# A change to a kernel

A Trainium2 kernel in Tile. Each change is traced through the code before it is run; then its result is given, and at the end why.

## The inputs

The reference program's inputs, by name, type and shape:

~~~text
x: float32 [4, 256, 256]
ctx_2048: float32 [4, 64, 256]
itok_BxS_0_1023: int32 [4, 256]
L0_xattn_ln_w: float32 [256]
L0_xattn_ln_b: float32 [256]
L0_xattn_wq: float32 [2048, 256]
L0_xattn_wq_scale: float32 []
L0_xattn_q_in_scale: float32 [256]
L0_xattn_wqx: float32 [2048, 256]
L0_xattn_wqx_scale: float32 []
L0_xattn_qx_in_scale: float32 [256]
L0_xattn_wk: float32 [1024, 256]
L0_xattn_wk_scale: float32 []
L0_xattn_k_in_scale: float32 [256]
L0_xattn_wv: float32 [1024, 256]
L0_xattn_wv_scale: float32 []
L0_xattn_v_in_scale: float32 [256]
L0_xattn_w_kv_x: float32 [2048, 256]
L0_xattn_qln_w: float32 [128]
L0_xattn_qln_b: float32 [128]
L0_xattn_kln_w: float32 [128]
L0_xattn_kln_b: float32 [128]
L0_xattn_qxln_w: float32 [128]
L0_xattn_qxln_b: float32 [128]
L0_xattn_kxln_w: float32 [128]
L0_xattn_kxln_b: float32 [128]
L0_xattn_wproj: float32 [256, 4096]
L0_xattn_proj_w_scale: float32 []
L0_xattn_proj_in_scale: float32 []
L0_xattn_proj_smooth: float32 [4096]
L0_ffn_gate_weight: float32 [32, 256]
L0_ffn_gate_up_proj: float32 [32, 192, 256]
L0_ffn_down_proj: float32 [32, 256, 96]
L0_ffn_similarity: float32 [32, 32]
L1_xattn_W_kvc: float32 [256, 64]
L1_xattn_W_dq: float32 [256, 96]
L1_xattn_W_uq: float32 [96, 2048]
L1_xattn_W_qr: float32 [96, 1024]
L1_xattn_W_uk: float32 [64, 2048]
L1_xattn_W_kr: float32 [64, 64]
L1_xattn_W_uv: float32 [64, 2048]
L1_xattn_W_o: float32 [2048, 256]
L1_ffn_wq_gate: int32 [704, 256]
L1_ffn_s_gate: float32 [704]
L1_ffn_wq_up: int32 [704, 256]
L1_ffn_s_up: float32 [704]
L1_ffn_wq_down: int32 [256, 704]
L1_ffn_s_down: float32 [256]
~~~

## The kernel

This version passes the check below. Parts that the changes do not touch are left out, as marked.

~~~python
import math
from contextlib import ExitStack
import concourse.bass as bass
from concourse import mybir
from concourse.masks import make_identity
F32 = mybir.dt.float32
F32R = mybir.dt.float32r
BF16 = mybir.dt.bfloat16
U16 = mybir.dt.uint16
U32 = mybir.dt.uint32
I32 = mybir.dt.int32
AF = mybir.ActivationFunctionType
# ... lines 13 to 15 left out
P = 128
B, S, H = 4, 256, 256
SC = 64
NT = B * S // P
KC = H // P
EPS = 1e-5
NH, D = 16, 128
# ... lines 23 to 27 left out
KVC, QC, R = 64, 96, 64
# ... lines 29 to 32 left out
COLS = {}
_at = 0
for _name, _n in (
    ("ln_w", 2), ("ln_b", 2), ("in_scale", 8),
    ("qln_w", 1), ("qln_b", 1), ("kln_w", 1), ("kln_b", 1),
    ("qxln_w", 1), ("qxln_b", 1), ("kxln_w", 1), ("kxln_b", 1),
    ("smooth", 32), ("s_gate", HC), ("s_up", HC),
    ("ws", 4), ("proj_in", 1), ("proj_w", 1),
):
    COLS[_name] = (_at, _n)
    _at += _n
NCOL = _at
def build(tc, ctx, t, out):
    nc = tc.nc
    const = ctx.enter_context(tc.tile_pool(name="const", bufs=1))
    small = ctx.enter_context(tc.tile_pool(name="small", bufs=3))
    ln = ctx.enter_context(tc.tile_pool(name="ln", bufs=2))
    psum = ctx.enter_context(tc.tile_pool(name="psum", bufs=8, space=PSUM))
    def bank(name):
        return psum.tile([P, 512], F32, tag="bank", name=name)
    xs = const.tile([P, NT, H], F32, name="xs")
    for n in range(NT):
        nc.sync.dma_start(xs[:, n, :], t["x"][n * P : (n + 1) * P, :])
    cols = const.tile([P, NCOL], F32, name="cols")
    nc.sync.dma_start(cols[:], t["cols"])
    ctxT = const.tile([P, KC, B * SC], F32, name="ctxT")
    nc.sync.dma_start(ctxT[:], t["ctxT"].rearrange("(k p) n -> p k n", p=P))
    def col(name, i=0, rows=P):
        at = COLS[name][0] + i
        return cols[:rows, at : at + 1]
    ident = const.tile([P, P], F32, name="ident")
    make_identity(nc, ident[:])
    mhalf = const.tile([P, 16], F32, name="mhalf")
    nc.gpsimd.memset(mhalf[:], -0.5)
# ... lines 67 to 72 left out
    def rstd_of(dst, var, name):
        n = var.shape[-1]
        ve = small.tile([P, n], F32, tag="ve", name=f"ve_{name}")
        nc.vector.tensor_scalar(ve[:], var, EPS, None, ALU.add)
        nc.gpsimd.tensor_tensor(dst, ve[:], mhalf[:, :n], ALU.pow)
    def layer_norm(dst, src, name):
        st = small.tile([P, 6], F32, tag="ln_st", name=f"ln_st_{name}")
        nc.vector.bn_stats(st[:], src)
        mv = small.tile([P, 2], F32, tag="ln_mv", name=f"ln_mv_{name}")
        nc.vector.bn_aggr(mv[:], st[:])
        rs = small.tile([P, 1], F32, tag="ln_rs", name=f"ln_rs_{name}")
        rstd_of(rs[:], mv[:, 1:2], name)
        nc.vector.tensor_scalar(dst, src, mv[:, 0:1], rs[:], ALU.subtract, ALU.mult)
    def transposed_rows(dst, name):
        for m in range(NT // 2):
            ps = bank(f"ps_{name}_{m}")
            psv = ps[:].rearrange("p (n k s) -> p n k s", n=2, k=KC)
            for i in range(2):
                n = 2 * m + i
                xn = ln.tile([P, H], F32, tag="xn", name=f"xn_{name}_{n}")
                layer_norm(xn[:], xs[:, n, :], f"{name}_{n}")
                for k in range(KC):
                    nc.tensor.transpose(psv[:, i, k, :], xn[:, k * P : (k + 1) * P], ident[:])
            dv = dst[:, :, 2 * m * P : (2 * m + 2) * P].rearrange("p k (n s) -> p n k s", n=2)
            for i in range(2):
                if i == 0:
                    nc.vector.tensor_copy(dv[:, i], psv[:, i])
                else:
                    nc.scalar.copy(dv[:, i], psv[:, i])
    def fp8_round(pool, dst, yb, shape, name):
        nc.vector.tensor_scalar(yb, yb, FP8_MAX, -FP8_MAX, ALU.min, ALU.max)
        cb = pool.tile([P, *shape], BF16, tag="fp8_c", bufs=2, name=f"fp8_c_{name}")
        nc.vector.tensor_scalar(cb[:].bitcast(U16), yb.bitcast(U16), 0x7F80, None, ALU.bitwise_and)
        nc.vector.tensor_scalar(cb[:], cb[:], 2.0**-6, 1.5 * 2.0**4, ALU.max, ALU.mult)
        nc.vector.tensor_tensor(yb, yb, cb[:], ALU.add)
        nc.gpsimd.tensor_tensor(dst, yb, cb[:], ALU.subtract)
    def softmax_rows(dst, src, scale, name):
        mx = small.tile([P, 8], F32, tag="sr_mx", name=f"sr_mx_{name}")
        nc.vector.tensor_reduce(mx[:], src, AX.X, ALU.max)
        nc.vector.tensor_tensor(dst, src, mx[:].unsqueeze(2).to_broadcast([P, 8, SC]), ALU.subtract)
        nc.scalar.activation(dst, dst, AF.Exp, scale=scale)
        sm = small.tile([P, 8], F32, tag="sr_sm", name=f"sr_sm_{name}")
        nc.vector.tensor_reduce(sm[:], dst, AX.X, ALU.add)
        nc.vector.reciprocal(sm[:], sm[:])
        nc.gpsimd.tensor_tensor(dst, dst, sm[:].unsqueeze(2).to_broadcast([P, 8, SC]), ALU.mult)
    with ExitStack() as l0:
        one = l0.enter_context(tc.tile_pool(name="l0one", bufs=1))
        wraw = l0.enter_context(tc.tile_pool(name="l0raw", bufs=2))
        wpool = l0.enter_context(tc.tile_pool(name="l0w", bufs=1))
        unit = l0.enter_context(tc.tile_pool(name="l0unit", bufs=2))
        stage = l0.enter_context(tc.tile_pool(name="l0stage", bufs=3))
        quant = l0.enter_context(tc.tile_pool(name="l0quant", bufs=2))
        prob = l0.enter_context(tc.tile_pool(name="l0prob", bufs=2))
# ... lines 126 to 131 stand in the diff
            cols[:, COLS["in_scale"][0] : COLS["in_scale"][0] + 8].rearrange("p (j k) -> p j k", k=KC),
            cols[:, COLS["ws"][0] : COLS["ws"][0] + 4].unsqueeze(2).to_broadcast([P, 4, KC]),
            ALU.mult,
        )
        r_sm = one.tile([P, 32], F32, name="r_sm")
        nc.vector.reciprocal(r_sm[:], cols[:, COLS["smooth"][0] : COLS["smooth"][0] + 32])
        pscale = one.tile([P, 1], F32, name="pscale")
        nc.vector.tensor_tensor(pscale[:], col("proj_in"), col("proj_w"), ALU.mult)
        qaff = one.tile([P, 4], F32, name="qaff")
        for i, name in enumerate(("qln_w", "qln_b", "qxln_w", "qxln_b")):
            nc.vector.tensor_scalar(qaff[:, i : i + 1], col(name), isd, None, ALU.mult)
        def halves(dst, src, j, name):
            for k in range(src.shape[1]):
                if j is None:
                    nc.scalar.copy(dst[:, k, 0, :], src[:, k, :])
                    nc.gpsimd.tensor_tensor(dst[:, k, 1, :], src[:, k, :], dst[:, k, 0, :].bitcast(F32), ALU.subtract)
                else:
                    nc.scalar.mul(dst[:, k, 0, :], src[:, k, :], sw[:, j, k : k + 1])
                    nc.vector.scalar_tensor_tensor(
# ... lines 151 to 161 stand in the diff
                at = (j * NH + 4 * c) * D
                nc.sync.dma_start(w[:], t["wproj"][at : at + 4 * D, :].rearrange("(h p) n -> p h n", p=P))
# ... lines 164 to 170 stand in the diff
        def output_weights(c):
            w = wpool.tile([P, 8, 2, H], F32R, tag="wp", name=f"wp2_{c}")
            for j in range(2):
# ... lines 174 to 224 stand in the diff
                cut = slice(h * D, (h + 1) * D)
                nc.scalar.activation(
                    qn[:, cut], src[:, cut], AF.Identity,
# ... lines 228 to 274 stand in the diff
                c, b = self.c, self.b
                name = f"{c}_{b}_{i}"
# ... lines 277 to 283 stand in the diff
                            nc.tensor.matmul(
                                dst, xq[:, j, k, tok], wt[:, k, m, :],
# ... lines 286 to 303 stand in the diff
                ps = []
                for i in range(2):
                    name = f"{self.name}_{g}_{i}"
                    sc = bank(f"ps_s_{name}")
                    for h in range(2):
                        nc.tensor.matmul(
                            sc[:, h * S : (h + 1) * S], self.qT[:, 2 * g + h, i * P : (i + 1) * P], self.kT[:, g, :],
                            start=True, stop=True,
                        )
                    nc.vector.tensor_reduce(
                        mx[:, 2 * i : 2 * i + 2], sc[:].rearrange("p (h s) -> p h s", h=2), AX.X, ALU.max, negate=True
                    )
                    p = prob.tile([P, 2, S], F32, tag="p", bufs=5, name=f"p_{name}")
                    ps.append(p)
                    for h in range(2):
                        at = slice(2 * i + h, 2 * i + h + 1)
                        nc.scalar.activation(
                            p[:, h, :], sc[:, h * S : (h + 1) * S], AF.Exp, bias=mx[:, at], accum_out=sm[:, at]
                        )
                rc = small.tile([P, 4], F32, tag="rc", name=f"rc_{self.name}_{g}")
                nc.vector.reciprocal(rc[:], sm[:])
                for i in range(2):
                    for h in range(2):
                        at = slice(2 * i + h, 2 * i + h + 1)
                        nc.gpsimd.tensor_scalar(ps[i][:, h, :], ps[i][:, h, :], rc[:, at], 1.0, ALU.mult, ALU.mult)
                self.ps[g] = ps
            def weighted(self, g):
                c, b, name = self.c, self.b, f"{self.name}_{g}"
                if self.cats[0] is None:
                    self.cats[0] = quant.tile([P, 4, S], BF16, tag="fp8_y", bufs=3, name=f"cat_{c}_{b}_0")
                ps = self.ps.pop(g)
                pT = prob.tile([P, 2, 2, S], F32, tag="pT", bufs=2, name=f"pT_{name}")
                for i in range(2):
                    pt = bank(f"ps_pt_{name}_{i}")
                    for m in range(2):
                        for h in range(2):
                            at = (2 * m + h) * P
                            nc.tensor.transpose(pt[:, at : at + P], ps[i][:, h, m * P : (m + 1) * P], ident[:])
                    nc.scalar.copy(
                        pT[:, :, :, i * P : (i + 1) * P], pt[:].rearrange("p (m h s) -> p m h s", m=2, h=2)
                    )
                self.pT = pT
            def gather(self, g):
                c, b = self.c, self.b
                o = bank(f"ps_o_{self.name}_{g}")
                for m in range(2):
                    nc.tensor.matmul(
                        o[:], self.v[:, m, g * D : (g + 1) * D], self.pT[:, m].rearrange("p h s -> p (h s)"),
                        start=(m == 0), stop=(m == 1),
                    )
                for h in range(2):
# ... lines 355 to 361 stand in the diff
                for i in range(2):
# ... lines 363 to 369 stand in the diff
            def cross_transpose(self):
                pt = bank(f"ps_xt_{self.name}")
                ptv = pt[:].rearrange("p (g s) -> p g s", g=2)
                for i in range(2):
                    for g in range(2):
                        at = 4 * i + 2 * g
                        nc.tensor.transpose(
                            ptv[:, g, i * P : (i + 1) * P], self.px[:, at : at + 2, :].rearrange("p h s -> p (h s)"), ident[:]
# ... lines 378 to 384 stand in the diff
                for g in range(2):
# ... lines 386 to 392 stand in the diff
                    for h in range(2):
                        hh = 2 * g + h
# ... lines 395 to 461 stand in the diff
    NK = B * SC
    def load(pool, name, shape, dtype=F32):
        a = pool.tile(shape, dtype, name=f"w_{name}")
        src = t[name]
        if len(shape) == 3:
            src = src.rearrange("(k p) n -> p k n", p=P)
        nc.sync.dma_start(a[:], src)
        return a
    mk = keep.tile([QC, B, NH, SC], F32, name="mk")
    vo = keep.tile([P, B, NP, H], F32, name="vo")
    krblk = keep.tile([P, B, 2, SC], F32, name="krblk")
    bad = keep.tile([P, NT, SC], F32, name="bad")
    with ExitStack() as l0:
        one = l0.enter_context(tc.tile_pool(name="moe1", bufs=1))
        work = l0.enter_context(tc.tile_pool(name="moe", bufs=3))
        wts = l0.enter_context(tc.tile_pool(name="moew", bufs=3))
        early = l0.enter_context(ExitStack())
        set1 = early.enter_context(tc.tile_pool(name="l1set", bufs=1))
        set2 = early.enter_context(tc.tile_pool(name="l1setw", bufs=2))
        w_kvc, w_uk = load(set1, "W_kvc2", [P, KC, 2 * KVC]), load(set1, "W_uk", [KVC, NH * D])
        w_uqT = load(set1, "W_uqT", [P, NH, QC])
        w_kr, w_krs = load(set1, "W_kr", [KVC, P]), load(set1, "W_krs", [KVC, P])
        cos, sin = load(keep, "cos", [P, S]), load(keep, "sin", [P, S])
        w_uvT, w_o = load(set1, "W_uvT2", [P, NH, 2 * KVC]), load(set1, "W_o", [P, NH, H])
        sel = one.tile([3 * NE, EC, P], BF16, name="sel")
        nc.sync.dma_start(sel[:], t["sel"].rearrange("e (c p) -> e c p", p=P))
        segi = load(keep, "seg", [P, NT], I32)
        identb = one.tile([P, P], BF16, name="identb")
        nc.vector.tensor_copy(identb[:], ident[:])
        offd = one.tile([P, P], F32, name="offd")
        nc.vector.tensor_scalar(offd[:], ident[:], -1.0, 1.0, ALU.mult, ALU.add)
        nc.vector.tensor_tensor(simb[:], simb[:], offd[:], ALU.mult)
        nc.vector.tensor_tensor(simb[:], simb[:], ident[:], ALU.add)
        iota = one.tile([P, NE], F32, name="iota")
        nc.gpsimd.iota(iota[:], [[1, NE]], base=0, channel_multiplier=0, allow_small_or_imprecise_dtypes=True)
        xT = one.tile([P, KC, B * S], F32, name="moe_xT")
        transposed_rows(xT, "m")
        ps = bank("ps_router")
        lg = ps[:, : NT * NE].rearrange("p (n e) -> p n e", n=NT)
        for n in range(NT):
            for k in range(KC):
                nc.tensor.matmul(
                    lg[:, n, :], xT[:, k, n * P : (n + 1) * P], gateT[:, k, :], start=(k == 0), stop=(k == KC - 1)
                )
        pr = one.tile([P, NT, NE], F32, name="pr")
        m8 = one.tile([P, NT], F32, name="m8")
        nc.vector.tensor_reduce(m8[:], lg, AX.X, ALU.max)
        nc.vector.tensor_tensor(pr[:], lg, m8[:].unsqueeze(2).to_broadcast([P, NT, NE]), ALU.subtract)
        nc.scalar.activation(pr[:], pr[:], AF.Exp)
        nc.vector.tensor_reduce(m8[:], pr[:], AX.X, ALU.add)
        nc.vector.reciprocal(m8[:], m8[:])
        nc.vector.tensor_tensor(pr[:], pr[:], m8[:].unsqueeze(2).to_broadcast([P, NT, NE]), ALU.mult)
        tv = one.tile([P, NT, TOPK], F32, name="tv")
        ti = one.tile([P, NT, TOPK], U32, name="ti")
# ... lines 516 to 518 left out
        tif = one.tile([P, NT * TOPK], F32, name="tif")
        nc.vector.tensor_copy(tif[:], ti[:].rearrange("p n k -> p (n k)"))
        oh = one.tile([P, NT, TOPK, NE], F32, name="oh")
        ohv = oh[:].rearrange("p n k e -> p (n k) e")
        nc.vector.tensor_tensor(
            ohv,
            tif[:].unsqueeze(2).to_broadcast([P, NT * TOPK, NE]),
            iota[:].unsqueeze(1).to_broadcast([P, NT * TOPK, NE]),
            ALU.is_equal,
        )
        wt = one.tile([P, NT, TOPK], F32, name="wt")
        nc.vector.tensor_reduce(m8[:], tv[:], AX.X, ALU.add)
        nc.vector.tensor_scalar(m8[:], m8[:], 1e-12, None, ALU.max)
        nc.vector.reciprocal(m8[:], m8[:])
        nc.vector.tensor_tensor(wt[:], tv[:], m8[:].unsqueeze(2).to_broadcast([P, NT, TOPK]), ALU.mult)
        cand = one.tile([P, NT, NSEL, NSEL], F32, name="cand")
        for m in range(2):
            pt = bank(f"ps_oh_{m}")
# ... lines 537 to 541 left out
            ohT = work.tile([P, 512], F32, tag="ohT", bufs=2, name=f"ohT_{m}")
            nc.scalar.copy(ohT[:], pt[:])
            rows = bank(f"ps_sim_{m}")
            for i in range(4):
                n = 4 * m + i
                cut = slice(i * P, (i + 1) * P)
                nc.tensor.matmul(rows[:, cut], ohT[:, cut], simb[:], start=True, stop=True)
                pd = work.tile([P, NSEL, NSEL, NE], F32, tag="pd", bufs=2, name=f"pd_{n}")
                nc.vector.tensor_tensor(
                    pd[:],
                    rows[:, cut].rearrange("p (j e) -> p j e", j=NSEL).unsqueeze(2).to_broadcast([P, NSEL, NSEL, NE]),
                    oh[:, n, :NSEL, :].unsqueeze(1).to_broadcast([P, NSEL, NSEL, NE]),
                    ALU.mult,
                )
                nc.vector.tensor_reduce(cand[:, n], pd[:], AX.X, ALU.add)
        cv = cand[:].rearrange("p n j i -> p (n j) i")
        NJ = NT * NSEL
        best = one.tile([P, NJ], F32, name="best")
        nc.vector.tensor_reduce(best[:], cv, AX.X, ALU.max)
        eq = one.tile([P, NJ, NSEL], F32, name="eq")
        nc.vector.tensor_tensor(eq[:], cv, best[:].unsqueeze(2).to_broadcast([P, NJ, NSEL]), ALU.is_equal)
        left = one.tile([P, NJ], F32, name="left")
        nc.vector.tensor_scalar(left[:], eq[:, :, 0], -1.0, 1.0, ALU.mult, ALU.add)
        for i in range(1, NSEL):
            nc.vector.tensor_tensor(eq[:, :, i], eq[:, :, i], left[:], ALU.mult)
            if i < NSEL - 1:
                nc.vector.tensor_tensor(left[:], left[:], eq[:, :, i], ALU.subtract)
        wu = one.tile([P, NJ], F32, name="wu")
        wuv = wu[:].rearrange("p (n j) -> p n j", n=NT)
        nc.vector.tensor_scalar(wu[:], best[:], THRESHOLD, None, ALU.is_ge)
        nc.vector.tensor_tensor(wuv, wuv, wt[:, :, NSEL:], ALU.mult)
        nc.vector.tensor_tensor(wt[:, :, NSEL:], wt[:, :, NSEL:], wuv, ALU.subtract)
        nc.vector.tensor_tensor(eq[:], eq[:], wu[:].unsqueeze(2).to_broadcast([P, NJ, NSEL]), ALU.mult)
        gain = one.tile([P, NT, NSEL], F32, name="gain")
        nc.vector.tensor_reduce(gain[:], eq[:].rearrange("p (n j) i -> p n i j", n=NT), AX.X, ALU.add)
        nc.vector.tensor_tensor(wt[:, :, :NSEL], wt[:, :, :NSEL], gain[:], ALU.add)
        nc.vector.tensor_tensor(
            ohv, ohv, wt[:].rearrange("p n k -> p (n k)").unsqueeze(2).to_broadcast([P, NT * TOPK, NE]), ALU.mult
        )
        cw = one.tile([P, NT, NE], F32, name="cw")
        nc.vector.tensor_reduce(cw[:], oh[:].rearrange("p n k e -> p n e k"), AX.X, ALU.add)
        ps = bank("ps_kvc")
        for k in range(KC):
            nc.tensor.matmul(ps[:, :NK], w_kvc[:, k, :], ctxT[:, k, :], start=(k == 0), stop=(k == KC - 1))
        kvT = set1.tile([KVC, NK], F32, name="kvT")
        nc.scalar.copy(kvT[:], ps[:KVC, :NK])
        kvblk = set1.tile([P, B, 2, SC], F32, name="kvblk")
        nc.gpsimd.memset(kvblk[:], 0.0)
        for i in range(2):
            rows = slice(i * KVC, (i + 1) * KVC)
            nc.scalar.copy(kvblk[rows, :, i, :], ps[rows, :NK].rearrange("p (b s) -> p b s", b=B))
        def key_pair(m):
            ps = bank(f"ps_kn_{m}")
            for i in range(2):
                h = 2 * m + i
                nc.tensor.matmul(
                    ps[:, i * NK : (i + 1) * NK], w_uk[:, h * D : (h + 1) * D], kvT[:], start=True, stop=True
                )
            kn = set2.tile([P, 2, NK], F32, tag="kn", bufs=3, name=f"l1kn_{m}")
            nc.scalar.copy(kn[:].rearrange("p h s -> p (h s)"), ps[:])
# ... lines 602 to 642 left out
        ps = bank("ps_kr")
# ... lines 644 to 647 left out
        for dst, tab, at in ((kr, cos, 0), (kr2, sin, NK)):
# ... lines 649 to 657 left out
        for i in range(2):
            rows = slice(i * R, (i + 1) * R)
# ... lines 660 to 692 left out
            pt = psum.tile([P, 512], BF16, tag="bank", name=f"ps_cw_{m}")
# ... lines 694 to 725 left out
        for half in range(2):
# ... lines 727 to 737 left out
            for m in range(2):
                xb = xs[:, 4 * half + 2 * m : 4 * half + 2 * m + 2, :].rearrange("p n d -> p (n d)")
                nc.vector.tensor_tensor(xb, ys[m][:], xb, ALU.add)
    late = ctx.enter_context(tc.tile_pool(name="late", bufs=1))
    with ExitStack() as l1:
        one = l1.enter_context(tc.tile_pool(name="l1one", bufs=1))
# ... lines 744 to 747 left out
        for half in range(2):
# ... lines 749 to 753 left out
        def rotated(b, hg):
# ... lines 755 to 757 left out
            for wt, tab, dst in ((w_qr, cos, qr), (w_qrs, sin, qr2)):
                ps = bank(f"ps_qr_{b}_{hg}")
                for i in range(2):
                    at = (2 * hg + i) * P
# ... lines 762 to 772 left out
        def scores(b, i, hh, qrs):
            mine = slice(i * P, (i + 1) * P)
            sc = bank(f"ps_ls_{b}_{i}_{hh}")
            nc.tensor.matmul(
                sc[:], qcT[:, (2 * b + i) * P : (2 * b + i + 1) * P],
                mk[:, b, 8 * hh : 8 * hh + 8, :].rearrange("p h s -> p (h s)"), start=True, stop=False,
            )
            for j in range(4):
                nc.tensor.matmul(
                    sc[:, j * P : (j + 1) * P], qrs[2 * hh + j // 2][:, j % 2, mine],
                    krblk[:, b].rearrange("p i s -> p (i s)"), start=False, stop=(j == 3),
                )
            p = work.tile([P, 8, SC], F32, tag="p", bufs=4, name=f"l1p_{b}_{i}_{hh}")
            nc.vector.tensor_tensor(
                p[:], sc[:].rearrange("p (h s) -> p h s", h=8),
                bad[:, 2 * b + i, :].unsqueeze(1).to_broadcast([P, 8, SC]), ALU.add,
            )
            softmax_rows(p[:], p[:], 1.0, f"l1_{b}_{i}_{hh}")
            return p
        def weighted(b, i, ps_):
            y = bank(f"ps_ly_{b}_{i}")
            for hh, p in enumerate(ps_):
                pt = bank(f"ps_lt_{b}_{i}_{hh}")
                for j in range(4):
                    nc.tensor.transpose(
                        pt[:, j * P : (j + 1) * P], p[:, 2 * j : 2 * j + 2, :].rearrange("p h s -> p (h s)"), ident[:]
                    )
                pT = work.tile([P, 4, P], F32, tag="pT", bufs=3, name=f"l1pT_{b}_{i}_{hh}")
                nc.scalar.copy(pT[:].rearrange("p j s -> p (j s)"), pt[:])
                for j in range(4):
                    nc.tensor.matmul(
                        y[:, :H], pT[:, j, :], vo[:, b, 4 * hh + j, :],
                        start=(hh == 0 and j == 0), stop=(hh == 1 and j == 3),
                    )
            n = 2 * b + i
            nc.vector.tensor_tensor(xs[:, n, :], y[:, :H], xs[:, n, :], ALU.add)
        waiting = []
        qrs = [rotated(0, hg) for hg in range(4)]
        for b in range(B):
            for i in range(2):
# ... lines 813 to 815 left out
                if waiting:
                    weighted(*waiting.pop())
                waiting.append((b, i, ps_))
        weighted(*waiting.pop())
    with ExitStack() as l1:
        one = l1.enter_context(tc.tile_pool(name="ffn1", bufs=1))
        work = l1.enter_context(tc.tile_pool(name="ffn", bufs=2))
        def less_zero_point(name, shape):
            qi = late.tile(shape, I32, name=f"i_{name}")
            wf = one.tile(shape, F32, name=f"w_{name}")
            rows = t[name].shape[0]
# ... lines 827 to 841 left out
        for half in range(2):
# ... lines 843 to 857 left out
        for half, hT in enumerate(hidden):
# ... lines 859 to 870 left out
def _layout(inputs):
# ... lines 872 to 900 left out
    half = R // 2
# ... lines 902 to 952 left out
~~~

## The check

Each version is built for the chip and then run in the instruction-level simulator with its race detector on. The run must end, and the outputs must be finite and agree with the reference within bounds. A version can fail by a data race, a semaphore race, a deadlock, NaN or inf, wrong values, a read of memory that it has not written, or a refusal by the build. The simulator fills memory that was never written with NaN and refuses most reads of bytes that still belong to an earlier tile. Tile gives a tile its slot at its first write; tiles of one tag take their slots in the order in which the code first writes them, while other ready work may be reordered; a deadlock over slots is found when the kernel is built. The race detector takes semaphore waits and drains, with what follows from them, as order. Queue order serves between TensorE's matmuls and transposes, except in the row-tile case below; on another engine it does not order a compute instruction's write after an earlier compute instruction's read, whatever the distance. It also counts as data races, when nothing orders them, two engines on one PSUM bank and 32-partition quadrant, reads included; two matmuls from different row tiles of one tiling mode into one bank and quadrant; and two Pool instructions in which different Q7 cores both read or both write the same 16 partitions, the cores being counted from each operand's start partition. A wait on an engine's compute instruction covers its earlier compute instructions. Most reads of SBUF or PSUM bytes last written under another tensor's name are refused, padding included.

## Change 1, to the kernel above

~~~diff
--- before.py
+++ after.py
@@ -126,6 +126,14 @@
         isd = 1.0 / math.sqrt(D)
         r_in = one.tile([P, 8], F32, name="r_in")
         nc.vector.reciprocal(r_in[:], cols[:, COLS["in_scale"][0] : COLS["in_scale"][0] + 8])
+        w_in = one.tile([P, 8], F32, name="w_in")
+        b_in = one.tile([P, 8], F32, name="b_in")
+        for dst, name in ((w_in, "ln_w"), (b_in, "ln_b")):
+            at = COLS[name][0]
+            nc.vector.tensor_tensor(
+                dst[:].rearrange("p (j k) -> p j k", k=KC), r_in[:].rearrange("p (j k) -> p j k", k=KC),
+                cols[:, at : at + KC].unsqueeze(1).to_broadcast([P, 4, KC]), ALU.mult,
+            )
         sw = one.tile([P, 4, KC], F32, name="sw")
         nc.vector.tensor_tensor(
             sw[:],
@@ -151,11 +159,13 @@
                         dst[:, k, 1, :], src[:, k, :], sw[:, j, k : k + 1], dst[:, k, 0, :].bitcast(F32), ALU.mult, ALU.subtract
                     )
         raws = {}
+        def load_raw(c, name, wide):
+            w = wraw.tile([P, KC, wide], F32, tag=f"raw{wide}", bufs=2 if wide == 512 else 3, name=f"{name}_{c}")
+            nc.sync.dma_start(w[:], t[name][:, c * wide : (c + 1) * wide].rearrange("(k p) n -> p k n", p=P))
+            raws[c, name] = w
         def load_weights(c):
-            for name, wide in (("wq", 512), ("wqx", 512), ("wk", 256), ("wv", 256), ("wkx", 256), ("wvx", 256)):
-                w = wraw.tile([P, KC, wide], F32, tag=f"raw{wide}", name=f"{name}_{c}")
-                nc.sync.dma_start(w[:], t[name][:, c * wide : (c + 1) * wide].rearrange("(k p) n -> p k n", p=P))
-                raws[c, name] = w
+            for name, wide in (("wq", 512), ("wk", 256), ("wv", 256), ("wqx", 512)):
+                load_raw(c, name, wide)
         def load_output(c):
             for j in range(2):
                 w = wraw.tile([P, 4, H], F32, tag="raw512", name=f"wp_{c}_{j}")
@@ -164,7 +174,7 @@
                 raws[c, "wp", j] = w
         def weights(c):
             w = {}
-            for j, (name, wide) in enumerate((("wq", 512), ("wqx", 512), ("wk", 256), ("wv", 256))):
+            for j, name, wide in ((0, "wq", 512), (2, "wk", 256), (3, "wv", 256), (1, "wqx", 512)):
                 w[name] = wpool.tile([P, KC, 2, wide], F32R, tag=name, name=f"{name}2_{c}")
                 halves(w[name], raws.pop((c, name)), j, f"{name}_{c}")
             return w
@@ -174,51 +184,52 @@
                 halves(w[:, 4 * j : 4 * j + 4], raws.pop((c, "wp", j)), None, f"wp_{c}_{j}")
             return w
         xq = one.tile([P, 4, KC, B * S], F32R, name="xq")
-        def quantize(b):
+        def normed_twice(dst, src, name):
+            st = small.tile([P, 6], F32, tag="ln_st", name=f"ln_st_{name}")
+            nc.vector.bn_stats(st[:], src)
+            mv = small.tile([P, 2], F32, tag="ln_mv", name=f"ln_mv_{name}")
+            nc.vector.bn_aggr(mv[:], st[:])
+            ve = small.tile([P, 1], F32, tag="ve", name=f"ve_{name}")
+            nc.vector.tensor_scalar(ve[:], mv[:, 1:2], 1.0 + EPS, EPS * EPS, ALU.mult, ALU.add)
+            rs = small.tile([P, 1], F32, tag="ln_rs", name=f"ln_rs_{name}")
+            nc.gpsimd.tensor_tensor(rs[:], ve[:], mhalf[:, :1], ALU.pow)
+            nc.vector.tensor_scalar(dst, src, mv[:, 0:1], rs[:], ALU.subtract, ALU.mult)
+        def rows(b):
             ps = bank(f"ps_ln_{b}")
             psv = ps[:].rearrange("p (k n s) -> p k n s", k=KC, n=2)
             for i in range(2):
                 n = 2 * b + i
                 xn = ln.tile([P, H], F32, tag="xn", name=f"xn_a_{n}")
-                layer_norm(xn[:], xs[:, n, :], f"a_{n}")
-                layer_norm(xn[:], xn[:], f"a2_{n}")
+                normed_twice(xn[:], xs[:, n, :], f"a_{n}")
                 for k in range(KC):
                     nc.tensor.transpose(psv[:, k, i, :], xn[:, k * P : (k + 1) * P], ident[:])
-            lnT = ln.tile([P, KC, S], F32, tag="lnT", name=f"lnT_{b}")
-            for k in range(KC):
-                nc.vector.tensor_scalar(
-                    lnT[:, k, :], ps[:, k * S : (k + 1) * S], col("ln_w", k), col("ln_b", k), ALU.mult, ALU.add
-                )
-            for half in range(2):
-                yb = quant.tile([P, 2, KC, S], BF16, tag="fp8_y", bufs=3, name=f"xy_{b}_{half}")
-                for i in range(2):
-                    for k in range(KC):
-                        j = (2 * half + i) * KC + k
-                        nc.scalar.mul(yb[:, i, k, :], lnT[:, k, :], r_in[:, j : j + 1])
-                fp8_round(
-                    quant,
-                    xq[:, 2 * half : 2 * half + 2, :, b * S : (b + 1) * S],
-                    yb[:],
-                    [2, KC, S],
-                    f"x_{b}_{half}",
-                )
-        def head_norms(st, n, name):
-            sm = small.tile([P, n], F32, tag="hn_sm", name=f"hn_sm_{name}")
-            nc.gpsimd.tensor_tensor(sm[:], st[:, :, 1], st[:, :, 4], ALU.add)
+            return ps
+        def quantize(b, half, ps):
+            yb = quant.tile([P, 2, KC, S], BF16, tag="fp8_y", bufs=3, name=f"xy_{b}_{half}")
+            for i in range(2):
+                for k in range(KC):
+                    j = (2 * half + i) * KC + k
+                    nc.scalar.activation(
+                        yb[:, i, k, :], ps[:, k * S : (k + 1) * S], AF.Identity,
+                        bias=b_in[:, j : j + 1], scale=w_in[:, j : j + 1],
+                    )
+            fp8_round(quant, xq[:, 2 * half : 2 * half + 2, :, b * S : (b + 1) * S], yb[:], [2, KC, S], f"x_{b}_{half}")
+        def head_norms(st, n, cuts, name):
+            ms = small.tile([P, n, 2], F32, tag="hn_ms", name=f"hn_ms_{name}")
+            nc.vector.tensor_tensor(ms[:], st[:, :, 1:3], st[:, :, 4:6], ALU.add)
             df = small.tile([P, n], F32, tag="hn_df", name=f"hn_df_{name}")
-            nc.gpsimd.tensor_tensor(df[:], st[:, :, 1], st[:, :, 4], ALU.subtract)
-            m2 = small.tile([P, n], F32, tag="hn_m2", name=f"hn_m2_{name}")
-            nc.gpsimd.tensor_tensor(m2[:], st[:, :, 2], st[:, :, 5], ALU.add)
-            nc.gpsimd.tensor_tensor(df[:], df[:], df[:], ALU.mult)
+            nc.vector.tensor_tensor(df[:], st[:, :, 1], st[:, :, 4], ALU.subtract)
+            nc.vector.scalar_tensor_tensor(df[:], df[:], D / 4.0, df[:], ALU.mult, ALU.mult)
             var = small.tile([P, n], F32, tag="hn_var", name=f"hn_var_{name}")
-            nc.vector.scalar_tensor_tensor(var[:], df[:], D / 4.0, m2[:], ALU.mult, ALU.add)
+            nc.vector.tensor_tensor(var[:], df[:], ms[:, :, 1], ALU.add)
             nc.vector.tensor_scalar(var[:], var[:], 1.0 / D, EPS, ALU.mult, ALU.add)
             rs = small.tile([P, n], F32, tag="hn_rs", name=f"hn_rs_{name}")
-            nc.gpsimd.tensor_tensor(rs[:], var[:], mhalf[:, :n], ALU.pow)
             nb = small.tile([P, n], F32, tag="hn_nb", name=f"hn_nb_{name}")
-            nc.vector.scalar_tensor_tensor(nb[:], sm[:], -0.5, rs[:], ALU.mult, ALU.mult)
+            for a, z in cuts:
+                nc.gpsimd.tensor_tensor(rs[:, a:z], var[:, a:z], mhalf[:, a:z], ALU.pow)
+                nc.vector.scalar_tensor_tensor(nb[:, a:z], ms[:, a:z, 0], -0.5, rs[:, a:z], ALU.mult, ALU.mult)
             return rs, nb
-        def normed_transpose(dst, src, nh, rs, nb, at, w, b, name):
+        def normed_transpose(dst, src, nh, rs, nb, at, w, b, name, split=None):
             qn = stage.tile([P, 4 * D], F32, tag="qn", name=f"qn_{name}")
             ps = bank(f"ps_t_{name}")
             for h in range(nh):
@@ -228,47 +239,52 @@
                     bias=nb[:, at + h : at + h + 1], scale=rs[:, at + h : at + h + 1],
                 )
                 nc.tensor.transpose(ps[:, cut], qn[:, cut], ident[:])
-            nc.vector.tensor_scalar(
-                dst, ps[:, : nh * D].rearrange("p (h s) -> p h s", h=nh), w, b, ALU.mult, ALU.add
-            )
+            if split is None:
+                made = ps[:, : nh * D].rearrange("p (h s) -> p h s", h=nh)
+            else:
+                made = ps[:, : nh * D].rearrange("p (m g s) -> p m g s", m=split[0], g=split[1])
+            nc.vector.tensor_scalar(dst, made, w, b, ALU.mult, ALU.add)
         ctx2 = one.tile([P, KC, B, 2, SC], F32, name="ctx2")
         for i in range(2):
             nc.gpsimd.tensor_copy(ctx2[:, :, :, i, :], ctxT[:].rearrange("p k (b s) -> p k b s", b=B))
+        kxs = one.tile([P, 4, 2, B * SC], F32, name="kxs")
+        vxs = one.tile([P, 4, B, 256], F32, name="vxs")
         def context(c):
             wkx, wvx = raws.pop((c, "wkx")), raws.pop((c, "wvx"))
-            kxT = unit.tile([P, 2, B * SC], F32, tag="kxT", name=f"kxT_{c}")
+            ps = bank(f"ps_kx_{c}")
             for m in range(2):
-                ps = bank(f"ps_kx_{c}_{m}")
                 for k in range(KC):
                     nc.tensor.matmul(
-                        ps[:, :256], ctxT[:, k, m * P : (m + 1) * P], wkx[:, k, :], start=(k == 0), stop=(k == KC - 1)
-                    )
-                st = small.tile([P, 2, 6], F32, tag="kx_st", name=f"kx_st_{c}_{m}")
-                for g in range(2):
-                    nc.vector.bn_stats(st[:, g, :], ps[:, g * D : (g + 1) * D])
-                rs, nb = head_norms(st, 2, f"kx_{c}_{m}")
-                normed_transpose(
-                    kxT[:, :, m * P : (m + 1) * P], ps, 2, rs, nb, 0, col("kxln_w"), col("kxln_b"), f"kx_{c}_{m}"
-                )
-            vx = unit.tile([P, B, 256], F32, tag="vx", name=f"vx_{c}")
+                        ps[:, m * 256 : (m + 1) * 256], ctxT[:, k, m * P : (m + 1) * P], wkx[:, k, :],
+                        start=(k == 0), stop=(k == KC - 1),
+                    )
+            st = small.tile([P, 4, 6], F32, tag="kx_st", name=f"kx_st_{c}")
+            for g in range(4):
+                nc.vector.bn_stats(st[:, g, :], ps[:, g * D : (g + 1) * D])
+            rs, nb = head_norms(st, 4, [(0, 4)], f"kx_{c}")
             for m in range(2):
-                ps = bank(f"ps_vx_{c}_{m}")
+                pv = bank(f"ps_vx_{c}_{m}")
                 for i in range(2):
                     b = 2 * m + i
                     for k in range(KC):
                         nc.tensor.matmul(
-                            ps[:, i * 256 : (i + 1) * 256], ctx2[:, k, b].rearrange("p i s -> p (i s)"), wvx[:, k, :],
+                            pv[:, i * 256 : (i + 1) * 256], ctx2[:, k, b].rearrange("p i s -> p (i s)"), wvx[:, k, :],
                             start=(k == 0), stop=(k == KC - 1),
                         )
-                nc.scalar.copy(vx[:, 2 * m : 2 * m + 2, :].rearrange("p b n -> p (b n)"), ps[:])
-            return kxT, vx
+                nc.scalar.copy(vxs[:, c, 2 * m : 2 * m + 2, :].rearrange("p b n -> p (b n)"), pv[:])
+            yield
+            normed_transpose(
+                kxs[:, c].rearrange("p g (m s) -> p m g s", m=2), ps, 4, rs, nb, 0, col("kxln_w"), col("kxln_b"),
+                f"kx_{c}", (2, 2),
+            )
+            yield
         class Unit:
             def __init__(self, c, b):
                 self.c, self.b, self.name = c, b, f"{c}_{b}"
                 self.qT = unit.tile([P, 4, S], F32, tag="qT", name=f"qT_{c}_{b}")
                 self.qxT = unit.tile([P, 4, S], F32, tag="qxT", name=f"qxT_{c}_{b}")
                 self.kT = unit.tile([P, 2, S], F32, tag="kT", name=f"kT_{c}_{b}")
-                self.v = unit.tile([P, 2, 256], F32, tag="v", name=f"v_{c}_{b}")
+                self.v = unit.tile([P, 2, 256], F32, tag="v", bufs=3, name=f"v_{c}_{b}")
                 self.made, self.ps = {}, {}
                 self.cats, self.catq = [None, None], [None, None]
             def project(self, i, w):
@@ -277,7 +293,7 @@
                 tok = slice((2 * b + i) * P, (2 * b + i + 1) * P)
                 pq, pqx, pkv = bank(f"ps_q_{name}"), bank(f"ps_qx_{name}"), bank(f"ps_kv_{name}")
                 for dst, j, wt in (
-                    (pq[:], 0, w["wq"]), (pqx[:], 1, w["wqx"]), (pkv[:, :256], 2, w["wk"]), (pkv[:, 256:], 3, w["wv"])
+                    (pq[:], 0, w["wq"]), (pkv[:, :256], 2, w["wk"]), (pkv[:, 256:], 3, w["wv"]), (pqx[:], 1, w["wqx"])
                 ):
                     for k in range(KC):
                         for m in range(2):
@@ -286,18 +302,18 @@
                                 start=(k == 0 and m == 0), stop=(k == KC - 1 and m == 1),
                             )
                 st = small.tile([P, 10, 6], F32, tag="st", name=f"st_{name}")
-                for src, at, nh in ((pq, 0, 4), (pqx, 4, 4), (pkv, 8, 2)):
+                for src, at, nh in ((pq, 0, 4), (pkv, 4, 2), (pqx, 6, 4)):
                     for h in range(nh):
                         nc.vector.bn_stats(st[:, at + h, :], src[:, h * D : (h + 1) * D])
                 nc.scalar.copy(self.v[:, i, :], pkv[:, 256:])
-                self.made[i] = (pq, pqx, pkv, *head_norms(st, 10, name))
+                self.made[i] = (pq, pqx, pkv, *head_norms(st, 10, [(0, 6), (6, 10)], name))
             def transpose(self, i):
                 name = f"{self.name}_{i}"
                 mine = slice(i * P, (i + 1) * P)
                 pq, pqx, pkv, rs, nb = self.made.pop(i)
                 normed_transpose(self.qT[:, :, mine], pq, 4, rs, nb, 0, qaff[:, 0:1], qaff[:, 1:2], f"q_{name}")
-                normed_transpose(self.kT[:, :, mine], pkv, 2, rs, nb, 8, col("kln_w"), col("kln_b"), f"k_{name}")
-                normed_transpose(self.qxT[:, :, mine], pqx, 4, rs, nb, 4, qaff[:, 2:3], qaff[:, 3:4], f"qx_{name}")
+                normed_transpose(self.kT[:, :, mine], pkv, 2, rs, nb, 4, col("kln_w"), col("kln_b"), f"k_{name}")
+                normed_transpose(self.qxT[:, :, mine], pqx, 4, rs, nb, 6, qaff[:, 2:3], qaff[:, 3:4], f"qx_{name}")
             def scores(self, g):
                 mx = small.tile([P, 4], F32, tag="mx", name=f"mx_{self.name}_{g}")
                 sm = small.tile([P, 4], F32, tag="sm", name=f"sm_{self.name}_{g}")
@@ -355,7 +371,7 @@
                     hh = 2 * g + h
                     j = 4 * c + hh
                     nc.scalar.mul(self.cats[0][:, hh, :], o[:, h * S : (h + 1) * S], r_sm[:, j : j + 1])
-            def cross_scores(self, kxT):
+            def cross_scores(self):
                 c, b = self.c, self.b
                 sc = bank(f"ps_xs_{c}_{b}")
                 scv = sc[:].rearrange("p (j s) -> p j s", j=8)
@@ -363,7 +379,7 @@
                     for h in range(4):
                         nc.tensor.matmul(
                             scv[:, 4 * i + h, :], self.qxT[:, h, i * P : (i + 1) * P],
-                            kxT[:, h // 2, b * SC : (b + 1) * SC], start=True, stop=True,
+                            kxs[:, c, h // 2, b * SC : (b + 1) * SC], start=True, stop=True,
                         )
                 self.px = prob.tile([P, 8, SC], F32, tag="px", bufs=2, name=f"px_{c}_{b}")
                 softmax_rows(self.px[:], scv, 1.0, f"x_{c}_{b}")
@@ -378,7 +394,7 @@
                         )
                 self.pxT = prob.tile([P, 2, S], F32, tag="pxT", bufs=2, name=f"pxT_{self.name}")
                 nc.vector.tensor_copy(self.pxT[:], ptv)
-            def cross_gather(self, vx):
+            def cross_gather(self):
                 c, b = self.c, self.b
                 self.cats[1] = quant.tile([P, 4, S], BF16, tag="fp8_y", bufs=3, name=f"cat_{c}_{b}_1")
                 os = [bank(f"ps_xo_{c}_{b}_{h}") for h in range(2)]
@@ -386,7 +402,7 @@
                     for h in range(2):
                         rows = slice(h * SC, (h + 1) * SC)
                         nc.tensor.matmul(
-                            os[h][:, g * S : (g + 1) * S], vx[rows, b, g * D : (g + 1) * D], self.pxT[rows, g, :],
+                            os[h][:, g * S : (g + 1) * S], vxs[rows, c, b, g * D : (g + 1) * D], self.pxT[rows, g, :],
                             start=True, stop=True,
                         )
                 for g in range(2):
@@ -395,67 +411,98 @@
                         j = NH + 4 * c + hh
                         nc.scalar.mul(self.cats[1][:, hh, :], os[h][:, g * S : (g + 1) * S], r_sm[:, j : j + 1])
             def round(self, j):
-                self.catq[j] = quant.tile([P, 4, S], F32R, tag="fp8_q", bufs=4, name=f"catq_{self.name}_{j}")
+                self.catq[j] = quant.tile([P, 4, S], F32R, tag=f"fp8_q{j}", bufs=1, name=f"catq_{self.name}_{j}")
                 fp8_round(quant, self.catq[j][:], self.cats[j][:], [4, S], f"cat_{self.name}_{j}")
-            def output(self, wp):
-                y = bank(f"ps_y_{self.name}")
+            def output(self, j, wp):
+                if j == 1:
+                    self.y = bank(f"ps_y_{self.name}")
                 for i in range(2):
-                    for n in range(8):
-                        j, h = 1 - n // 4, n % 4
+                    for h in range(4):
                         for m in range(2):
                             nc.tensor.matmul(
-                                y[:, i * H : (i + 1) * H], self.catq[j][:, h, i * P : (i + 1) * P],
-                                wp[:, 4 * j + h, m, :], start=(n == 0 and m == 0), stop=(n == 7 and m == 1),
+                                self.y[:, i * H : (i + 1) * H], self.catq[j][:, h, i * P : (i + 1) * P],
+                                wp[:, 4 * j + h, m, :], start=(j == 1 and i == 0 and h == 0 and m == 0),
+                                stop=(j == 0 and h == 3 and m == 1), skip_group_check=True,
                             )
-                xb = xs[:, 2 * self.b : 2 * self.b + 2, :].rearrange("p n d -> p (n d)")
-                nc.vector.scalar_tensor_tensor(xb, y[:], pscale[:], xb, ALU.mult, ALU.add)
+                if j == 0:
+                    xb = xs[:, 2 * self.b : 2 * self.b + 2, :].rearrange("p n d -> p (n d)")
+                    nc.vector.scalar_tensor_tensor(xb, self.y[:], pscale[:], xb, ALU.mult, ALU.add)
         order = [(c, b) for c in range(4) for b in range(B)]
-        w, wp, kv, us = {}, {}, {}, {}
+        w, wp, us = {}, {}, {}
+        load_raw(0, "wkx", 256)
+        load_raw(0, "wvx", 256)
         load_weights(0)
-        quantize(0)
+        ps = rows(0)
+        quantize(0, 0, ps)
         w[0] = weights(0)
-        kv[0] = context(0)
+        quantize(0, 1, ps)
+        kx = [context(0)]
+        next(kx[0])
+        ps = rows(1)
+        us[0] = Unit(0, 0)
+        us[0].project(0, w[0])
+        next(kx[0])
         load_output(0)
+        for c in range(1, 4):
+            load_raw(c, "wkx", 256)
+            load_raw(c, "wvx", 256)
+        quantize(1, 0, ps)
+        us[0].transpose(0)
+        us[0].project(1, w[0])
+        quantize(1, 1, ps)
+        kx.append(context(1))
+        next(kx[1])
+        us[0].transpose(1)
+        next(kx[1])
         wp[0] = output_weights(0)
-        us[0] = Unit(0, 0)
-        for i in range(2):
-            us[0].project(i, w[0])
-            us[0].transpose(i)
-        for u, (c, b) in enumerate(order):
-            now, last = us[u], us.pop(u - 1, None)
-            after = None
+        for u in range(len(order) + 1):
+            now, last, after = us.get(u), us.pop(u - 1, None), None
+            c, b = order[u] if now else (None, None)
             if u + 1 < len(order):
-                if c == 0 and b + 1 < B:
-                    quantize(b + 1)
                 after = us[u + 1] = Unit(*order[u + 1])
                 after.project(0, w[after.c])
-            now.scores(0)
-            now.cross_scores(kv[c][0])
             if last is not None:
-                last.output(wp[last.c])
-                if last.c != c:
+                last.weighted(1)
+                last.cross_transpose()
+            if now is not None:
+                now.scores(0)
+            if last is not None:
+                last.gather(1)
+                last.cross_gather()
+                last.round(0)
+            if now is not None:
+                now.cross_scores()
+            if last is not None:
+                last.round(1)
+            if u < 2:
+                kx.append(context(u + 2))
+                next(kx[-1])
+                ps = rows(u + 2)
+                quantize(u + 2, 0, ps)
+            if after is not None:
+                after.transpose(0)
+                after.project(1, w[after.c])
+            if u < 2:
+                next(kx[-1])
+                quantize(u + 2, 1, ps)
+            if b == 1 and c < 3:
+                load_weights(c + 1)
+            if b == 2 and c < 3:
+                w[c + 1] = weights(c + 1)
+            if now is not None:
+                now.scores(1)
+                now.weighted(0)
+            if last is not None:
+                last.output(1, wp[last.c])
+            if now is not None:
+                now.gather(0)
+            if last is not None:
+                last.output(0, wp[last.c])
+                if now is not None and last.c != c:
                     load_output(c)
                     wp[c] = output_weights(c)
             if after is not None:
-                after.transpose(0)
-                after.project(1, w[after.c])
-            now.scores(1)
-            now.weighted(0)
-            now.cross_transpose()
-            now.gather(0)
-            now.cross_gather(kv[c][1])
-            now.round(1)
-            if b == 1 and c < 3:
-                load_weights(c + 1)
-            if after is not None:
                 after.transpose(1)
-            now.weighted(1)
-            if b == 2 and c < 3:
-                w[c + 1] = weights(c + 1)
-                kv[c + 1] = context(c + 1)
-            now.gather(1)
-            now.round(0)
-        us.pop(len(order) - 1).output(wp[3])
     keep = ctx.enter_context(tc.tile_pool(name="l1keep", bufs=1))
     scale = 1.0 / math.sqrt(D + R)
     NP = NH // 2
~~~

### Trace

1. Hunks, in order.
 - `w_in`, `b_in`: two new [P, 8] tiles in pool `one`.
 - `load_raw`: tag `raw256` goes to 3 buffers. Loads and `weights` are reordered to q, k, v, qx.
 - `normed_twice`, `rows`, `quantize(b, half, ps)`: two norms fold into one, `lnT` goes, and ScalarE reads PSUM directly.
 - `head_norms`: sums on VectorE, `cuts` for the pow.
 - `normed_transpose` gains `split`. `context` becomes a generator writing `kxs`, `vxs`. `v` has 3 buffers.
 - `project`: statistics order 0:4 q, 4:6 k, 6:10 qx.
 - `round`: tags `fp8_q0`, `fp8_q1`, one buffer each. `output(j, wp)` keeps one bank across two calls.
 - The driver loop runs 17 trips; the second half of a unit moves into the next trip.

2. Is the folded norm equal? After the first, variance is v/(v+e). The second divides by sqrt(v/(v+e)+e), so together they divide by sqrt(v(1+e)+e²). The code has `1.0 + EPS, EPS * EPS, ALU.mult, ALU.add`, the same. Then (xn·ln_w + ln_b)·r_in = xn·w_in + b_in. Index j runs over 4×KC and the broadcast over the 4 supplies column k of `ln_w`. Only last-bit differences before bf16 remain.

3. Head statistics. `ms[:, :, 0]` is st1+st4 and `ms[:, :, 1]` is st2+st5, the old `sm` and `m2`. `df` becomes D/4·df², as before. Cuts (0,6),(6,10) cover all ten columns of `rs` and `nb`; (0,4) covers four. `mhalf` has 16. Offsets 0, 4 and 6 in `transpose` match the new `st` order.

4. Context layout. Column m·256+g·128 of `ps_kx` is head g of context rows m·128 on, index 2m+g, matching `st[:, g, :]` over four and `made` with m=2, g=2. The destination `"p g (m s) -> p m g s"` is [P, 2, 2, 128], the same shape. Context 0 fills `kxs[:, 0]` and `vxs[:, 0]` before the loop, context 1 before it, contexts 2 and 3 on trips 0 and 1. Chunk 1 is first used on trip 4. Each generator gets two `next` calls, reaching its second yield after `normed_transpose`.

5. Can `raw256` lock up? First writes run wkx0, wvx0, wk0, wv0, then wkx1, wvx1, wkx2, wvx2, wkx3, wvx3, wk1, wv1. The fourth, wv0, needs a release, and its reader `weights(0)` stands before `context(0)`. wkx0 is read only by the four `ps_kx_0` matmuls. Those need `ctxT`, wkx0 and a bank; only `ps_ln_0` is ahead, and its transposes do not use weights. TensorE therefore reaches them while ScalarE waits for wv0. Later, contexts 1, 2 and 3 free slots in the order needed, before wk1 on trip 1. No cycle closes.

6. `raw512`: wq0, wqx0, then the two wp0 halves, then wq1, wqx1 on trip 1, freed by `weights(1)` on trip 2; wp1 on trip 4. `wpool` has one buffer: unit 3's last projection is `after.project(1)` on trip 2, just ahead of `weights(1)`. `wp[1]` is made after `last.output(0, ...)` of unit 3 on trip 4.

7. Tile lifetimes, trip u. `v` of u-1 is read by `gather(1)` after u+1's `project(0)` has written: three live, three buffers. `qT`, `kT`: two live, since u's last read is `scores(1)`. `p`: at most four of five. `px` of u-1 is transposed before u's is written. `fp8_y`: round(0) and round(1) release u-1's pair before u's `gather(0)` writes. `fp8_q0`, `fp8_q1` are read by the outputs of the same trip. `hn_rs`, `hn_nb`: two held at once, three buffers.

8. Banks, eight. On trip 0, `after.project(0)` holds 3; then `ps_kx` 1, `ps_vx` 2 for a moment, `ps_ln` 1: seven at most. After `transpose(0)` the three pass to `project(1)`. Later 3, plus `ps_y`, plus one `ps_o`. Each holder's reader follows in code without needing a ninth bank.

9. Does `output` accumulate correctly? Only i=0,h=0,m=0 of j=1 has `start`. The Trainium skill's PSUM page states that this clears the bits of the whole bank, so i=1 columns overwrite at first touch and then add. `gather(0)` between the calls uses another bank. The j=0 matmuls add to the columns j=1 wrote. VectorE reads after j=0 only.

10. First and last trips. u=0: `us.pop(-1, None)` is None. u=16: `us.get(16)` is None, c and b are None, `b == 1` is false, and unit 15 finishes with `wp[3]`. `xs` for b=3 is read on trip 1; unit 3 writes it on trip 4. `xq` for b=2, 3 is complete a trip before its projection. Later `rows = ...` in `build` rebinds the name after its last call.

11. Space, bytes per partition.
 - `one`: 32768+4096+8192+16384+320 = 61760.
 - `wraw` 14336, `wpool` 40960, `unit` 26624, `stage` 6144.
 - `quant` 6144+4096+8192 = 18432; `prob` 10240+8192+4096+4096 = 26624.
 - `ln` 2048; `small` about 2976 with rows rounded to 32.
 - Printed constants 11048 plus 8·HC.

 The printed sum is 210952 plus 8·HC, against about 212992 (the Trainium skill's SBUF page gives ≈208 KiB). Some 2 KiB remains for lines 67 to 72, which evidently hold `gateT` and `simb`; those are not printed. With `simb` at 512 bytes and a small `gateT` it fits narrowly. The change adds 4096+64 net: kxs, vxs +24576, raw and v +4096, against kxT, vx, lnT and fp8_q −24576.

12. Operands: ScalarE reads PSUM with [P, 1] scale and bias; GpSimd takes only SBUF tiles; VectorE `ms` inputs start at partition 0. The cross matmuls of 64 rows keep separate banks `os[0]`, `os[1]`. `skip_group_check` cannot be tested on the lines printed.

13. No failing order was found. The riskiest new access is the split `ps_y` accumulation, closed by its single `start` and by j=1 preceding j=0 in the same columns; the slim SBUF margin is the main doubt. The forecast is a pass.

Verdict before the run: it passes the check (chance of passing: 79 in 100).

### Result

The version passed the check.

## Why change 1 passed

A near version deadlocked:

~~~text
DeadlockException: Deadlock detected!
Tile wk2_2_2817 (needed by I-2818, InstActivation from kernel.py::157) is waiting for a slot of tag 'wk' of pool 'l0w' (bufs=1); all of that tag's slots are held by wk2_1_1500.
Tile wv_3_3470 (needed by I-3471, InstDMACopy from kernel.py::164) is waiting for a slot of tag 'raw256' of pool 'l0raw' (bufs=3); all of that tag's slots are held by wk_2_2151, wk_3_3468, wv_2_2153.
Tile wp_1_0_2232 (needed by I-2233, InstDMACopy from kernel.py::173) is waiting for a slot of tag 'raw512' of pool 'l0raw' (bufs=2); all of that tag's slots are held by wq_2_2149, wqx_2_2155.
[cut]
~~~

From that version to this one:

~~~diff
--- before.py
+++ after.py
@@ -486,5 +486,5 @@
                 next(kx[-1])
                 quantize(u + 2, 1, ps)
-            if b == 0 and c < 3:
+            if b == 1 and c < 3:
                 load_weights(c + 1)
             if b == 2 and c < 3:
~~~

The place most easily broken is tag `raw512`, two slots shared by `wq`, `wqx` and the two `wp` halves. By the Tile rule given under the check, tiles of one tag are first written in code order. On trip 4 (c=1, b=0) `load_output(c)` needs both slots for wp_1; with `if b == 1 and c < 3:` the loads of `wq` and `wqx` for chunk 2 come on trip 5, after `output_weights(1)` in the code, whose copies free the slots.

The near version loaded at `b == 0`, so on trip 4 wq_2 and wqx_2 took the slots before `load_output(1)`. The message shows wp_1_0 waiting for `raw512`, held by exactly those two. They are freed by `weights(2)` on trip 6, and wk2_2 there waits for wk2_1, as the message says. wk2_1 is released after the projections of unit 7, also on trip 6. Their banks come after `ps_y` of unit 4 in tag `bank`, and its first write, in `last.output(1, wp[last.c])` on trip 5, needs wp_1: a cycle. The message is cut and does not print that last link. wv_3 waiting for `raw256` likely follows from the stalled `weights(2)`. Chunk 0 escapes, because `load_output(0)` stands before the loop.

On a chip. No chip run of this version is shown, and a pass in the simulator leaves that open.

The trace in hindsight. The forecast was right. Step 6 is nearest: it puts wp1 on trip 4 and wq1, wqx1 on trip 1, but does not say that wq2 and wqx2 come on trip 5, after wp1, which is what the near version breaks. Step 8 is false in "seven at most": before `context(2)` on trip 0 the code also asks for two `ps_s` banks and one `ps_xs`, so 3+2+1+1+2+1 = 10 may be wanted, and all eight slots can be in use while later ones wait. Its "Later 3, plus `ps_y`, plus one `ps_o`" likewise leaves out the two `ps_s` banks of `scores(1)` and the two `ps_pt` banks of `weighted(0)`. The byte sum of step 11 recounts to 210952 plus 8·HC; it rested on the left-out HC and lines 67 to 72, and step 12 left `skip_group_check` open. The pass settles that the space suffices and the builder accepts the flag.

To carry over. When a prefetch moves to another trip of a pipelined loop, list the first writes of every tag it shares with other loads in code order, and check that each slot's release does not depend on a tile queued later in that tag.
